# A change to a kernel

A Trainium2 kernel in raw Bass. Each change is traced through the code before it is run; then its result is given, and at the end why.

## The inputs

From the reference program:

~~~python
kernel_name = 'mk_decoder_preln_d1_seqx_r2_8773e6'
~~~

The reference program's inputs, by name, type and shape:

~~~text
x: float32 [8, 100, 512]
ctx_1024: float32 [8, 722, 512]
mask_SxS2_ik0: int32 [100, 722]
L0_attn_Wg: float32 [512, 512]
L0_attn_bg: float32 [512]
L0_attn_Wv: float32 [512, 512]
L0_attn_bv: float32 [512]
L0_attn_Wd: float32 [512, 512]
L0_attn_bd: float32 [512]
L0_xattn_Wq: float32 [512, 512]
L0_xattn_Wk: float32 [512, 512]
L0_xattn_Wv: float32 [512, 512]
L0_ffn_w_gate: float32 [2048, 512]
L0_ffn_w_up: float32 [2048, 512]
L0_ffn_w_down: float32 [512, 2048]
~~~

## The kernel

This version passes the check below. Parts that the changes do not touch are left out, as marked.

~~~python
from contextlib import ExitStack
import concourse.bass as bass
from concourse import mybir
ALU = mybir.AluOpType
ACT = mybir.ActivationFunctionType
AX = mybir.AxisListType
F32 = mybir.dt.float32
BF16 = mybir.dt.bfloat16
I16 = mybir.dt.int16
I32 = mybir.dt.int32
U8 = mybir.dt.uint8
F32R = mybir.dt.float32r
P = 128
# ... lines 14 to 16 left out
def decoder_layer(nc, x, ctx_rows, ctx_cols, mask, WgT, bg, WvT, bv, WdT, bd, Wq, Wk, WxvT,
                  w_gateT, w_upT, w_downT, out):
    B, S, D = x.shape
    T = ctx_rows.shape[1]
    I = w_gateT.shape[1]
    KD = D // P
    KI = I // P
    HB = B // 2
    NT = B - 1
    SMALL = HB - 1
    ROWS = [P] * NT
    ROWS[SMALL] = B * S - (NT - 1) * P
    GROUPS = P // ROWS[SMALL]
    START = [sum(ROWS[:t]) for t in range(NT + 1)]
    assert GROUPS == 4 and all(START[t] < S * (t + 1) < START[t + 1] for t in range(NT))
    CUT = START[SMALL]
    HALF = [CUT, B * S - CUT]
    TILES = [range(0, SMALL), range(SMALL, NT)]
    PAD = P - ROWS[SMALL]
    TT = (T + P - 1) // P
    TR = T - (TT - 1) * P
    TH = T // 2
    NC = I // 512
    QC = I * D // P // 2048
    SCALE = float(D) ** -0.5
    assert T % 2 == 0 and TH < 512 and max(HALF) <= 512
    ROW_PARTS = ((P, 0, 3), (P, 3, TT - 1), (TR, TT - 1, TT))
# ... lines 44 to 50 stand in the diff
        def sb(name, shape, dt):
            return ctx.enter_context(nc.sbuf_tensor(name, shape, dt))
        def sem(name):
            return ctx.enter_context(nc.semaphore(name))
        w_gate = sb("w_gate", [P, KD, I], BF16)
        w_up = sb("w_up", [P, KD, I], BF16)
        w_down = sb("w_down", [P, KI, D], BF16)
        x1 = sb("x1", [P, NT, D], F32)
        maskbias = sb("maskbias", [P, T], F32)
        ident = sb("ident", [P, P], F32)
        ident_b = sb("ident_b", [P, P], BF16)
        ones = sb("ones", [P, P], F32)
        sel = sb("sel", [P, GROUPS, P // GROUPS], F32)
# ... lines 64 to 78 left out
        am, ra, s127, fac, cf0, hm, ha, hr, hsc = (col[:, i:i + 1] for i in range(5, 14))
        sg, cf, fo = ([col[:, i:i + 1], col[:, i + 1:i + 2]] for i in (14, 16, 18))
# ... lines 81 to 110 left out
        r_raw = region(32768)
# ... lines 112 to 150 left out
        ctx_raw = [r_w.at("ctx_raw0", [P, TT, D], F32)]
        ctxT_lo = r_w.at("ctxT_lo", [P, KD, T], F32R, over=r_w.start)
        ctx_lo = [r_w.at("ctx_lo0", [P, TT, D], F32R, over=ctx_at)]
# ... lines 154 to 157 left out
        ctx_hi = r_w.at("ctx_hi", [P, TT, D], F32R)
# ... lines 159 to 173 left out
        ys = r_m.at("ys", [P, D], F32)
        yT_hi = [r_m.at(f"yT_hi{i}", [P, KD, P], F32R) for i in range(2)]
        yT_lo = [r_m.at(f"yT_lo{i}", [P, KD, P], F32R) for i in range(2)]
# ... lines 177 to 183 stand in the diff
        part = hid[:, 512:512 + D]
        hidT = r_raw.at("hidT", [P, KI, P], BF16)
        res = [r_raw.at(f"res{i}", [P, D], F32) for i in range(2)]
# ... lines 187 to 189 left out
        psS = ctx.enter_context(nc.psum_tensor("psS", [P, 2, 512], F32))
        bank = [psS[:, 0, :], psS[:, 1, :]]
        bank += [ctx.enter_context(nc.psum_tensor(f"bank{i}", [P, 512], F32))[:, :] for i in range(2, 8)]
        psT, psY = bank[6], bank[7]
        psTb, psTi = psT.bitcast(BF16), psT.bitcast(I16)
# ... lines 195 to 205 left out
        stored = [sem(f"stored{i}") for i in range(2)]
# ... lines 207 to 217 left out
        hT_ready = sem("hT_ready")
# ... lines 219 to 229 left out
        tanh_ready = sem("tanh_ready")
# ... lines 231 to 236 left out
        sel_step = sem("sel_step")
        sel_ready = sem("sel_ready")
        scan_turned = sem("scan_turned")
        x1_ready = sem("x1_ready")
        wabs = sem("wabs")
        wabs_v = sem("wabs_v")
        wall_ready = sem("wall_ready")
        wstep = sem("wstep")
# ... lines 245 to 247 left out
        q_mm = sem("q_mm")
# ... lines 249 to 251 left out
        ctxT_hi_ready = [sem(f"ctxT_hi_ready{i}") for i in range(2)]
# ... lines 253 to 258 stand in the diff
        p_ready = sem("p_ready")
        p_turned = sem("p_turned")
        PT_hi_ready = sem("PT_hi_ready")
        PT_ready = sem("PT_ready")
# ... lines 263 to 279 left out
        up_mm = sem("up_mm")
        t_ready = sem("t_ready")
        pg_ready = sem("pg_ready")
        up_copied = sem("up_copied")
        hid_ready = sem("hid_ready")
        hid_ready_p = sem("hid_ready_p")
        hq_step = sem("hq_step")
        small_step = sem("small_step")
        max_last_ready = sem("max_last_ready")
        hsc_ready = sem("hsc_ready")
        hqi_ready = sem("hqi_ready")
        hqi_ready_a = sem("hqi_ready_a")
        hid_turned = sem("hid_turned")
        hidT_ready = sem("hidT_ready")
        part_mm = sem("part_mm")
        part_ready = sem("part_ready")
        down_mm = sem("down_mm")
# ... lines 297 to 308 stand in the diff
                return over_down[:, c * 2048:(c + 1) * 2048]
# ... lines 310 to 314 left out
        def gu_bank(f, c):
            if f == NT - 1:
                return ((bank[0], bank[1]), (bank[2], bank[4]), (bank[3], bank[5]), (bank[0], bank[1]))[c]
            return bank[2 + c % 2], bank[4 + c % 2]
        def h3_bank(f):
            return bank[0] if f == NT - 1 else bank[2]
        def piece(n):
# ... lines 322 to 330 stand in the diff
            if n != SMALL:
                return t[:, :, over]
            return t.rearrange("p k (g r) -> p k g r", g=GROUPS)[:, :, :, over]
# ... lines 334 to 338 left out
        def y_parts(b):
            cut = START[b] - b * S if b > 0 else 0
            parts = []
            if b > 0:
                parts.append((b - 1, slice(ROWS[b - 1] - cut, ROWS[b - 1]), slice(0, cut)))
            if b < NT:
# ... lines 345 to 351 stand in the diff
            return t.bitcast(F32)
        block = ctx.enter_context(nc.Block())
        @block.sync
        def _(sp):
# ... lines 356 to 389 left out
            def next_cols(b, hf):
                sp.wait_ge(s_mm[hf], 1 if b == 2 else b)
                load_cols(ctxT_raw, b, hf, ctxT_in[hf])
            def next_rows(b):
# ... lines 394 to 399 stand in the diff
            for par in range(2):
                sp.sem_inc(stored[par], 16)
            sp.wait_ge(sru_mm, 6 * KD)
# ... lines 403 to 421 left out
                next_cols(b + 2, 1)
# ... lines 423 to 429 stand in the diff
            pool.memset(ident_b[:, :], 0.0).then_inc(id_zero, 1)
# ... lines 431 to 450 left out
            def cols_lo(b, hf):
                t0, t1 = TW[hf]
                pool.wait_ge(ctxT_hi_ready[hf], b - WHOLE + 1)
                pool.tensor_tensor(ctxT_lo[:, :, t0:t1], ctxT_raw[:, :, t0:t1], as_f32(ctxT_hi[:, :, t0:t1]),
# ... lines 455 to 460 stand in the diff
                                       ALU.subtract).then_inc(ctx_ready, 1)
# ... lines 462 to 496 left out
        def _(pe):
            pe.wait_ge(consts, 2)
            def mm3(dst, w_hi, w_lo, x_hi, x_lo, start, stop):
                pe.matmul(dst, w_lo, x_hi, start=start, stop=False)
# ... lines 501 to 507 stand in the diff
                    t = pe.transpose(bk[:, k * w:(k + 1) * w], hst[n % 2][0:w, cols_of(k)], ident[0:w, 0:w])
                t.then_inc(h_turned, 1)
            def m_product(k):
                pe.wait_ge(*((qk_in[k], 32) if k == 0 else (qk_ready, 2 * k)))
                for t in range(KD):
                    if k == 0:
                        mm = pe.matmul(bank[t][:, 0:D], w_q[:, k, cols_of(t)], w_k[:, k, :], start=True, stop=False)
                    else:
                        mm = mm3(bank[t][:, 0:D], qk_hi[:, k - 1, 0, cols_of(t)], w_q_lo[:, k, cols_of(t)],
# ... lines 517 to 519 left out
            def sru(j, i0=0, i1=3, k0=0, k1=KD):
                h, e = divmod(j, KD)
                for i in range(i0, i1):
# ... lines 523 to 526 left out
                    elif h == 0:
                        pe.wait_ge(w_ready_p, 3 * (e - 1) + i + 1)
                    if j < 2:
# ... lines 530 to 537 stand in the diff
                    if k1 == KD:
                        mm.then_inc(sru_mm, 1)
            def turn_scan(j):
                h, e = divmod(j, KD)
                bk = bank[6 + e % 2]
                pe.wait_ge(scan_ready, j + 1)
# ... lines 544 to 557 stand in the diff
                    if h == 0:
# ... lines 559 to 568 stand in the diff
                pe.matmul(wall[m], ones[:, :], wsum[:, m, :], start=True, stop=True).then_inc(wall_ready, 1)
            for _ in range(16):
                pe.matmul(psT[:, 0:P], ident[:, :], ident[:, :], start=True, stop=True)
# ... lines 572 to 579 left out
            pe.wait_ge(hT_ready, SMALL)
            for j in range(2 * KD - 1):
                if j == KD:
# ... lines 583 to 603 stand in the diff
            turn_rows(NT + 2)
# ... lines 605 to 612 stand in the diff
                    if b == 1:
                        pe.wait_ge(ctxT_whole_in[hf], 16)
                    elif b < WHOLE:
                        pe.wait_ge(ctxT_in[hf], 16 * (b // 2 + 1))
                    else:
# ... lines 618 to 625 stand in the diff
                    if b == 0:
                        pe.wait_ge(q_ready, k + 1)
                    if b < WHOLE:
                        mm = pe.matmul(psS[0:S, hf, 0:t1 - t0], qT[:, k, b * S:(b + 1) * S], ctxT_whole[b][:, k, t0:t1],
                                       start=(k == 0), stop=(k == KD - 1))
                    else:
                        mm = mm3(psS[0:S, hf, 0:t1 - t0], qs_hi[b % 2][:, k, :], qs_lo[b % 2][:, k, :],
# ... lines 633 to 643 left out
            def pv(b, parts=(0, 1, 2)):
                if 0 in parts:
# ... lines 646 to 650 left out
                    if b < WHOLE:
# ... lines 652 to 659 stand in the diff
                        else:
                            mm = mm3(psY[0:S, :], PT_hi[0:r, j, :], PT_lo[0:r, j, :], ctx_hi[0:r, j, :], ctx_lo[b % 2][0:r, j, :],
# ... lines 662 to 678 left out
            def turn_q3(f, prev):
                n = ROWS[f]
                pe.wait_ge(q3_ready, f + 1)
                if prev:
                    pe.wait_ge(hidT_ready, 2 * f)
                elif f == 0:
                    pe.wait_ge(yT_ready, 3)
# ... lines 686 to 707 stand in the diff
                f, n = SMALL, ROWS[SMALL]
                pe.wait_ge(h3T_ready, f + 1)
# ... lines 710 to 716 stand in the diff
                pe.wait_ge(hqi_ready, SMALL + 1)
                for k in range(512 // P):
                    t = pe.transpose(to.bitcast(BF16)[:, cols_of(k)], hqi[:, cols_of(k)].bitcast(BF16), ident_b[:, :])
                t.then_inc(hid_turned, 2)
# ... lines 721 to 733 left out
            def turn_hid(f, half, to):
                n = ROWS[f]
                pe.wait_ge(*((hqi_ready_a, f - NT + 3) if half == 1 and f >= NT - 2 else (hqi_ready, f + 1)))
                if half == 1 and f < NT - 2:
                    pe.wait_ge(yT_ready, 2 * (f + 2) + 1)
                for i in range(KI // 2):
                    k = half * KI // 2 + i
                    t = pe.transpose(to.bitcast(BF16)[:, i * n:(i + 1) * n], hqi[0:n, cols_of(k)].bitcast(BF16), ident_b[0:n, 0:n])
                t.then_inc(hid_turned, 1)
            def down(f, to, k0=0, k1=KI):
                n = ROWS[f]
# ... lines 745 to 758 stand in the diff
                    down(f - 1, bank[5])
                scores(b + 1, 0, 0, KD - 1)
# ... lines 761 to 766 left out
                else:
                    for c in range(NC):
                        gate_up(f, c)
                pv(b)
# ... lines 771 to 790 stand in the diff
            q_rows(1, KD // 2, KD)
            pv(0)
            scores(1, 0)
            turn_y(0)
# ... lines 795 to 802 stand in the diff
            pe.wait_ge(wx_ready, 1)
# ... lines 804 to 818 stand in the diff
            turn_p(b)
            turn_hid(f - 1, 1, psT)
# ... lines 821 to 824 left out
            down(f - 1, bank[5], KI // 2, KI - 5)
            pe.wait_ge(h3T_ready, f + 1)
# ... lines 827 to 844 stand in the diff
                h = half_of(n)
                act.wait_ge(h_turned, n + 1)
                act.activation(hT_hi[h][:, :, piece(n)[2]], turned(n), ACT.Copy).then_inc(hT_hi_ready, 1)
# ... lines 848 to 870 left out
            def weight_abs(m, c):
                if c == 0:
                    act.wait_ge(raw_in[m], 16 if m != 1 else 16 * QC)
                if m == 2 and c == 0:
                    act.wait_ge(rounded, QC + 1)
                if m == 2 and c >= 2:
                    act.wait_ge(wabs, ABS_COUNT[m] - 4 + c - 1)
                act.activation(tern_chunk(m, c % 2 if m == 2 else c), raw_chunk(m, c), ACT.Abs, accum_out=wsum[:, m, c:c + 1]).then_inc(wabs, 1)
# ... lines 879 to 890 left out
            for j in range(2 * KD - 1):
# ... lines 892 to 900 left out
# ... lines 901 to 907 stand in the diff
            rows_hi(NT + 1)
# ... lines 909 to 914 stand in the diff
                act.wait_ge(s_mm[hf], b)
                act.activation(ctxT_hi[:, :, t0:t1], ctxT_raw[:, :, t0:t1], ACT.Copy).then_inc(ctxT_hi_ready[hf], 1)
# ... lines 917 to 928 left out
            def softmax(b, first=False):
                act.wait_ge(nmax_ready, b + 1)
                if not first:
                    act.wait_ge(p_turned, b)
                act.activation(pr[0:S, :], sm[0:S, :], ACT.Exp, bias=nmax, scale=SCALE, accum_out=rsum).then_inc(p_ready, 1)
# ... lines 934 to 941 left out
            def scale_y(b, first=False):
                act.wait_ge(pv_mm, b + 1)
                act.wait_ge(rinv_ready, b + 1)
                if not first:
                    act.wait_ge(y_turned, b)
                act.activation(ys[0:S, :], psY[0:S, :], ACT.Copy, scale=rinv).then_inc(ys_ready, 1)
            def y_hi(b):
                act.wait_ge(y_turned, b + 1)
                if b >= 2:
                    act.wait_ge(xv_mm, b - 1)
                for t, cols, here in y_parts(b):
                    act.activation(in_groups(yT_hi[t % 2], t, cols), for_groups(psT[:, 0:KD * S].rearrange("p (k s) -> p k s", k=KD)[:, :, here], t),
                                   ACT.Copy).then_inc(yT_hi_ready, 1)
            def tanh_gate(f, c, par, first=False):
                if c == 0:
                    act.wait_ge(sg_ready, f + 1)
                act.wait_ge(gate_mm, NC * f + c + 1)
                if not (first and c < 2):
                    act.wait_ge(pg_ready, NC * f + c - 1)
                act.activation(tt[c % 2][:, :], gu_bank(f, c)[0], ACT.Tanh, scale=sg[par]).then_inc(t_ready, NC if f == SMALL else 1)
            def copy_up(n):
                f, c = BY_POOL[n]
                if n == 0:
                    act.wait_ge(s_mm[1], B)
                act.wait_ge(up_mm, NC * f + c + 1)
                if n >= 2:
                    act.wait_ge(hid_ready_p, n - 1)
                act.activation(ups[n % 2][0:ROWS[f], :], gu_bank(f, c)[1][0:ROWS[f], :], ACT.Copy).then_inc(up_copied, 1)
            def round_second(f, src):
# ... lines 971 to 973 left out
                act.activation(hqi[0:n, I // 2:I], src[0:n, I // 2:I], ACT.Copy, scale=hsc[0:n, :]).then_inc(hqi_ready_a, 1)
            def copy_hid(f, half, at):
                act.wait_ge(hid_turned, 2 * f + half + 1)
# ... lines 977 to 985 stand in the diff
                act.activation(hidT[:, 0:512 // P, :], at.bitcast(I16)[:, 0:512].rearrange("p (k s) -> p k s", s=P),
                               ACT.Copy).then_inc(hidT_ready, 2)
            def copy_part(at):
                act.wait_ge(part_mm, 1)
# ... lines 990 to 996 stand in the diff
# ... lines 997 to 999 left out
# ... lines 1000 to 1014 stand in the diff
                    softmax(b + 1)
                    copy_hid(f, 0, bank[3])
# ... lines 1017 to 1049 left out
            y_hi(2)
            for c in range(1, NC):
# ... lines 1052 to 1058 stand in the diff
            p_hi(b)
# ... lines 1060 to 1080 stand in the diff
                rows, t, _ = piece(b)
# ... lines 1082 to 1131 left out
            def add_scan(j):
                h, e = divmod(j, KD)
                dve.wait_ge(scan_turned, j + 1)
                t0, t1 = TILES[h].start, TILES[h].stop
                if j == KD:
                    dve.wait_ge(copies_in, 16 * (GROUPS - 1))
                bk = bank[6 + e % 2][:, 0:(t1 - t0) * P].rearrange("s (t e) -> s t e", e=P)
                v = x1[:, t0:t1, cols_of(e)]
                dve.scalar_tensor_tensor(v, bk, 0.5, v, ALU.mult, ALU.add).then_inc(x1_ready, 1)
            def weight_abs(m, c):
                dve.wait_ge(raw_in[m], 16 if m != 1 else 16 * QC)
                dve.tensor_reduce(wsum[:, m, c:c + 1], raw_chunk(m, c), AX.X, ALU.add, apply_absolute_value=True).then_inc(wabs_v, 1)
# ... lines 1144 to 1189 left out
            for j in range(2 * KD - 1):
                if j == KD + 1:
# ... lines 1192 to 1202 stand in the diff
                    normalise(SMALL + 2)
                    rows_lo(SMALL + 1)
                    normalise(SMALL + 3)
                    weight_abs(0, 2)
                if j == 1:
                    rows_lo(SMALL + 2)
                    rows_lo(SMALL + 3)
                if j == 2:
                    add_scan(0)
                if 2 <= j < 2 * KD - 2:
# ... lines 1213 to 1222 stand in the diff
            rows_lo(NT + 2)
# ... lines 1224 to 1269 left out
            def ln3_mean(f, par):
                n, n0 = P, LN3 * f
                dve.wait_ge(x2_ready, f + 1)
                dve.bn_stats(stats[0:n, 0, :], x2[par][0:n, :]).then_inc(ln3_step, 1)
                dve.wait_ge(ln3_step, n0 + 1)
# ... lines 1275 to 1287 stand in the diff
                dve.tensor_scalar(am[0:n, :], am[0:n, :], CLIP_EPS, None, ALU.max).then_inc(ln3_step, 1)
                dve.wait_ge(ln3_step, n0 + 4)
# ... lines 1290 to 1299 left out
                dve.tensor_scalar(cf0[0:n, :], fac[0:n, :], gu_inv[0:n, 0:1], 0.5, ALU.mult, ALU.mult).then_inc(ln3_step, 1)
                dve.wait_ge(ln3_step, n0 + 8)
                dve.tensor_scalar(cf[par][0:n, :], cf0[0:n, :], fac[0:n, :], None, ALU.mult).then_inc(ln3_step, 1)
# ... lines 1303 to 1311 stand in the diff
                hc = hid[0:n, c * 512:(c + 1) * 512]
                dve.wait_ge(t_ready, NC * f + c + 1)
                dve.scalar_tensor_tensor(hc, tt[c % 2][0:n, :], 1.0, gu_bank(f, c)[0][0:n, :], ALU.add, ALU.mult).then_inc(pg_ready, 1)
# ... lines 1315 to 1333 left out
            def scale_small(f, par):
# ... lines 1335 to 1344 left out
                dve.wait_ge(hq_step, n0 + 2)
                dve.reciprocal(hr[:, :], ha[:, :]).then_inc(hq_step, 1)
                dve.wait_ge(hq_step, n0 + 3)
# ... lines 1348 to 1356 stand in the diff
                dve.wait_ge(hid_ready, NC * f + c + 1)
                dve.tensor_reduce(hm4[0:n, c:c + 1], hid[0:n, c * 512:(c + 1) * 512], AX.X, ALU.max,
                                  apply_absolute_value=True).then_inc(hq_step, 1)
            def last_gate(f, c):
                n = ROWS[f]
                dve.wait_ge(t_ready, NC * f + c + 1)
                if f == NT - 1 and c == 0:
                    dve.wait_ge(s_mm[1], B)
                dve.scalar_tensor_tensor((hid_last if f == NT - 1 else hid)[0:n, c * 512:(c + 1) * 512], tt[c % 2][0:n, :], 1.0,
                                         gu_bank(f, c)[0][0:n, :], ALU.add, ALU.mult).then_inc(pg_ready, 1)
# ... lines 1367 to 1376 left out
            def hidden_scale(f, par):
# ... lines 1378 to 1386 left out
                dve.wait_ge(hq_step, n0 + 2)
                dve.reciprocal(hr[0:n, :], ha[0:n, :]).then_inc(hq_step, 1)
# ... lines 1389 to 1394 stand in the diff
                hidden_scale(f, par)
                dve.wait_ge(hsc_ready, f + 1)
# ... lines 1397 to 1410 left out
            def result(f, at=bank[5]):
                n, par = ROWS[f], f % 2
                dve.wait_ge(down_mm, f + 1)
                dve.wait_ge(hq_step, HQ * f + (HQ - NC if f == NT - 1 else HQ))
                dve.wait_ge(stored[par], 16 * (f // 2 + 1))
                dve.scalar_tensor_tensor(res[par][0:n, :], at[0:n, :], fo[par][0:n, :], x2[par][0:n, :], ALU.mult, ALU.add).then_inc(res_ready, 1)
# ... lines 1417 to 1419 left out
            def both(b, f):
# ... lines 1421 to 1424 left out
                result(f - 1)
# ... lines 1426 to 1431 stand in the diff
                    hidden_all(f)
# ... lines 1433 to 1446 left out
            rows_lo(n + 1)
# ... lines 1448 to 1457 stand in the diff
            weight_round(1, 2)
# ... lines 1459 to 1465 left out
            dve.wait_ge(wx_hi_ready, 1)
# ... lines 1467 to 1472 stand in the diff
            softmax_max(1, 1)
# ... lines 1474 to 1495 left out
            b, f, last = B - 1, NT - 2, NT - 1
# ... lines 1497 to 1501 left out
            y_lo(b, 0)
# ... lines 1503 to 1540 stand in the diff
    from concourse import mybir as _mybir
# ... lines 1542 to 1575 left out
~~~

## The check

Each version is built for the chip and then run in the instruction-level simulator with its race detector on. The run must end, and the outputs must be finite and agree with the reference within bounds. A version can fail by a data race, a semaphore race, a deadlock, NaN or inf, wrong values, a read of memory that it has not written, or a refusal by the build. The simulator fills memory that was never written with NaN and refuses most reads of bytes that still belong to an earlier tile.

## Change 1, to the kernel above

~~~diff
--- before.py
+++ after.py
@@ -44,7 +44,6 @@
     ABS_AT = {1: [(0, 0), (0, 1)], 2: [(0, 3), (1, 0), (1, 1)], 3: [(1, 2), (1, 3)]}
     ABS_COUNT = [3, 7, 11]
     ROUND_AT = {2: [(0, 0), (0, 1)], 3: [(0, 2), (0, 3)], 4: [(1, 0)], 5: [(1, 1)]}
-    TOTAL_AT = {3: 0, 5: 1}
     WHOLE = 3
     assert QC == 4 and KD == 4 and HB == 4
     with ExitStack() as ctx:
@@ -177,7 +176,7 @@
         r_raw.back()
         x2 = [r_raw.at(f"x2{i}", [P, D], F32) for i in range(2)]
         q3i = r_raw.at("q3i", [P, D], I16)
-        h3T = r_raw.at("h3T", [P, KD, P], BF16)
+        h3T = [r_raw.at(f"h3T{i}", [P, KD, P], BF16) for i in range(2)]
         tt = [r_raw.at(f"tt{i}", [P, 512], F32) for i in range(2)]
         hid = r_raw.at("hid", [P, I], F32)
         hqi = r_raw.at("hqi", [P, I], I16)
@@ -253,6 +252,7 @@
         ctxT_ready = [sem(f"ctxT_ready{i}") for i in range(2)]
         ctx_hi_ready = sem("ctx_hi_ready")
         ctx_ready = sem("ctx_ready")
+        ctx_ready_v = sem("ctx_ready_v")
         s_mm = [sem(f"s_mm{i}") for i in range(2)]
         sm_ready = sem("sm_ready")
         nmax_ready = sem("nmax_ready")
@@ -297,12 +297,14 @@
         res_ready = sem("res_ready")
         passed = sem("passed")
         LN3 = 9
+        HID_PARTS = [0, KI // 4, KI // 2]
         HQ = NC + 4
         TW = [(0, T // 2 + T // 2 % 2), (T // 2 + T // 2 % 2, T)]
         PT_PARTS = ((0, P, 3), (3, P, TT - 4), (TT - 1, TR, 1))
-        BY_POOL = [(NT - 2, 2), (NT - 2, 3), (NT - 1, 0), (NT - 1, 1), (NT - 1, 2)]
+        BY_POOL = [(NT - 2, 0), (NT - 2, 1), (NT - 2, 2), (NT - 2, 3), (NT - 1, 0), (NT - 1, 1), (NT - 1, 2)]
+        LAST_PART = (SMALL + 2, 2)
         tern = [w_gate, w_up, w_down]
-        wall = [bank[5][:, 0:QC], bank[5][:, 0:QC], psT[:, 0:QC]]
+        wall = [bank[7][:, CUT:CUT + QC], bank[5][:, 0:QC], psT[:, 0:QC]]
         over_down = w_down[:, :, :].rearrange("p a b -> p (a b)").bitcast(F32)
         def raw_chunk(m, c):
             if m == 1 and c < 2:
@@ -322,9 +324,11 @@
             t = n % NT
             c0 = START[t] - (CUT if t >= SMALL else 0)
             return slice(0, ROWS[t]), t, slice(c0, c0 + ROWS[t])
+        def turn_bank(n):
+            return bank[6 + (n + n // NT) % 2]
         def turned(n):
             w = ROWS[n % NT]
-            return bank[6 + n % 2][:, 0:KD * w].rearrange("p (k s) -> p k s", k=KD)
+            return turn_bank(n)[:, 0:KD * w].rearrange("p (k s) -> p k s", k=KD)
         def half_of(n):
             return int(n % NT >= SMALL)
         def in_groups(t, n, over):
@@ -345,7 +349,7 @@
                 parts.append((b, slice(0, S - cut), slice(cut, S)))
             return parts
         def p_bank(b, i):
-            return bank[2 + i] if b == 1 else bank[i]
+            return bank[2 + i] if b in (1, 2) else bank[i]
         def cols_of(e):
             return slice(e * P, (e + 1) * P)
         def as_f32(t):
@@ -394,6 +398,13 @@
                 sp.wait_ge(pv_mm, b - 1)
                 load_rows(ctx_raw[b % 2], b)
             def store(f):
+                if f == NT - 1:
+                    for half in range(2):
+                        over = slice(half * D // 2, (half + 1) * D // 2)
+                        sp.wait_ge(res_ready, f + half + 1)
+                        sp.dma_start(out.rearrange("b s d -> (b s) d")[START[f]:START[f + 1], over],
+                                     res[f % 2][0:ROWS[f], over]).then_inc(stored[f % 2], 16)
+                    return
                 sp.wait_ge(res_ready, f + 1)
                 sp.dma_start(out.rearrange("b s d -> (b s) d")[START[f]:START[f + 1], :],
                              res[f % 2][0:ROWS[f], :]).then_inc(stored[f % 2], 16)
@@ -423,7 +434,7 @@
             for f in range(B - 5, NT):
                 store(f)
             for par in range(2):
-                sp.wait_ge(stored[par], 16 * ((NT + 1 - par) // 2 + 1))
+                sp.wait_ge(stored[par], 16 * ((NT + 1 - par) // 2 + 1 + int(par == (NT - 1) % 2)))
         @block.gpsimd
         def _(pool):
             pool.memset(ident[:, :], 0.0).then_inc(id_zero, 1)
@@ -455,6 +466,8 @@
                                    ALU.subtract).then_inc(ctxT_ready[hf], 1)
             def rows_lo(b, par, parts=(0, 1, 2)):
                 for n in parts:
+                    if (b, n) == LAST_PART:
+                        continue
                     r, j0, j1 = ROW_PARTS[n]
                     pool.wait_ge(ctx_hi_ready, 3 * (b - WHOLE) + n + 1)
                     pool.tensor_tensor(ctx_lo[par][0:r, j0:j1, :], ctx_raw[par][0:r, j0:j1, :], as_f32(ctx_hi[0:r, j0:j1, :]),
@@ -501,7 +514,7 @@
                 pe.matmul(dst, w_hi, x_lo, start=False, stop=False)
                 return pe.matmul(dst, w_hi, x_hi, start=False, stop=stop)
             def turn_rows(n):
-                bk = bank[6 + n % 2]
+                bk = turn_bank(n)
                 w = ROWS[n % NT]
                 pe.wait_ge(h_ready, n + 1)
                 for k in range(KD):
@@ -530,8 +543,8 @@
                         pe.wait_ge(m_ready, min(3 * j + i + 1, KD))
                     elif k0 == 0:
                         pe.wait_ge(tanh_ready, 3 * (j - 2) + i + 1)
-                    if i == 2 and j in TOTAL_AT:
-                        pe.wait_ge(wstep, 3 * TOTAL_AT[j] + 1)
+                    if i == 2 and j == 5:
+                        pe.wait_ge(wstep, 4)
                     for k in range(k0, k1):
                         mm = mm3(bank[3 * (j % 2) + i][:, 0:HALF[h]], w_hi[:, i, k, cols_of(e)], w_lo[:, i, k, cols_of(e)],
                                  hT_hi[h][:, k, :], hT_lo[h][:, k, :], k == 0, k == KD - 1)
@@ -544,14 +557,14 @@
                 if j < 2:
                     pe.wait_ge(hT_ready, NT - e % 2)
                 elif j >= 2 * KD - 2:
-                    pe.wait_ge(hT_ready, NT + 2 + e % 2)
+                    pe.wait_ge(hT_ready, NT + 3 - e % 2)
                 elif j >= 2:
                     pe.wait_ge(x1_ready, j - 1)
                 for i, n in enumerate(TILES[h]):
                     stop = PAD + piece(n)[2].stop
                     t = pe.transpose(bk[:, cols_of(i)], scanT[:, e, stop - P:stop], ident[:, :])
                 t.then_inc(scan_turned, 1)
-            def q_rows(h, t0, t1):
+            def q_rows(h, t0, t1, k0=0, k1=KD):
                 if t0 == 0:
                     pe.wait_ge(hT_ready, NT + TILES[h].stop)
                 for t in range(t0, t1):
@@ -559,10 +572,11 @@
                         pe.wait_ge(tanh_ready, 3 * (2 * KD - 2) + t + 1)
                     elif t == 0:
                         pe.wait_ge(q_ready, KD)
-                    for k in range(KD):
+                    for k in range(k0, k1):
                         mm = mm3(bank[2 * h + t][:, 0:HALF[h]], M_hi[:, k, cols_of(t)], M_lo[:, k, cols_of(t)],
                                  hT_hi[h][:, k, :], hT_lo[h][:, k, :], k == 0, k == KD - 1)
-                    mm.then_inc(q_mm, 1)
+                    if k1 == KD:
+                        mm.then_inc(q_mm, 1)
             def weight_total(m):
                 pe.wait_ge(wabs, ABS_COUNT[m])
                 pe.wait_ge(wabs_v, 1)
@@ -583,21 +597,26 @@
                     pe.wait_ge(hT_ready, NT)
                 sru(j, 0, 1)
                 if j == 3:
+                    sru(j, 1, 2)
                     turn_scan(0)
                     turn_scan(1)
-                if j in TOTAL_AT:
-                    pe.wait_ge(tanh_ready, 3 * (j - 2) + 3)
-                    weight_total(TOTAL_AT[j])
-                sru(j, 1, 3)
+                    weight_total(0)
+                    sru(j, 2, 3)
+                else:
+                    if j == 5:
+                        pe.wait_ge(tanh_ready, 3 * (j - 2) + 3)
+                        weight_total(1)
+                    sru(j, 1, 3)
                 if j == 1 or j == 2:
                     for n in (SMALL + 2 * j - 2, SMALL + 2 * j - 1):
                         pe.wait_ge(hT_ready, n - 1)
                         turn_rows(n)
                 elif j > 2:
                     turn_scan(j - 1)
-            pe.wait_ge(x1_ready, KD + 2)
+            pe.wait_ge(x1_ready, KD + 1)
             turn_rows(NT)
             sru(2 * KD - 1, 0, 1)
+            pe.wait_ge(x1_ready, KD + 2)
             turn_rows(NT + 1)
             sru(2 * KD - 1, 1, 2)
             pe.wait_ge(hT_ready, NT + 1)
@@ -605,8 +624,10 @@
             sru(2 * KD - 1, 2, 3)
             turn_scan(2 * KD - 2)
             q_rows(0, 0, 1)
+            q_rows(0, 1, 2, 0, KD // 2)
             turn_scan(2 * KD - 1)
-            q_rows(0, 1, KD)
+            q_rows(0, 1, 2, KD // 2, KD)
+            q_rows(0, 2, KD)
             def scores(b, hf, k0=0, k1=KD):
                 t0, t1 = TW[hf]
                 if k0 == 0:
@@ -618,8 +639,11 @@
                         pe.wait_ge(ctxT_ready[hf], b - WHOLE + 1)
                 if k0 == 0 and b == 2:
                     pe.wait_ge(sm_ready, 3 + hf)
-                elif k0 == 0 and hf == 0 and b > 0:
-                    pe.wait_ge(*((PT_hi_ready, 3 * b) if b <= WHOLE else (PT_ready, 3 * (b - WHOLE))))
+                elif k0 == 0 and hf == 0 and b in (1, WHOLE):
+                    if b == 1:
+                        pe.wait_ge(PT_hi_ready, 3)
+                elif k0 == 0 and hf == 0 and b > WHOLE:
+                    pe.wait_ge(PT_ready, 3 * (b - WHOLE))
                 if k0 == 0 and hf == 0 and b >= WHOLE:
                     pe.wait_ge(qs_ready, b - WHOLE + 1)
                 for k in range(k0, k1):
@@ -652,8 +676,10 @@
                         pe.wait_ge(ctx_in[b % 2], 32 * (b // 2 + 1))
                 for n in parts:
                     r, j0, j1 = ROW_PARTS[n]
-                    if b >= WHOLE:
-                        pe.wait_ge(ctx_ready, 3 * (b - WHOLE) + n + 1)
+                    if (b, n) == LAST_PART:
+                        pe.wait_ge(ctx_ready_v, 1)
+                    elif b >= WHOLE:
+                        pe.wait_ge(ctx_ready, 3 * (b - WHOLE) + n + (0 if b > LAST_PART[0] else 1))
                     for j in range(j0, j1):
                         if b < WHOLE:
                             mm = pe.matmul(psY[0:S, :], PT_whole[0:r, j, :], ctx_whole[b][0:r, j, :], start=(j == 0), stop=(j == TT - 1))
@@ -686,22 +712,27 @@
                 for k in range(KD):
                     t = pe.transpose(psTb[:, k * n:(k + 1) * n], q3i[0:n, cols_of(k)].bitcast(BF16), ident_b[0:n, 0:n])
                 t.then_inc(q3_turned, 1)
-            def gate_up(f, c):
+            def gate_up(f, c, halfway=None):
                 n, first, last = ROWS[f], f == 0, f == NT - 1
                 if first and c == 0:
                     pe.wait_ge(tern_ready, 2 * QC)
                 if c == 0:
                     pe.wait_ge(h3T_ready, f + 1)
-                if c >= 2 and not last:
+                if c >= 2 and f < NT - 2:
                     pe.wait_ge(hid_ready, NC * f + c - 1)
+                elif c >= 2 and not last:
+                    pe.wait_ge(pg_ready, NC * f + c - 1)
+                    pe.wait_ge(up_copied, c - 1)
                 if c >= 1 and last:
                     pe.wait_ge(pg_ready, NC * f + c - 2)
-                    pe.wait_ge(up_copied, c)
+                    pe.wait_ge(up_copied, c + 2)
                 for i, (w, done) in enumerate(((w_gate, gate_mm), (w_up, up_mm))):
                     if c == 1 and i == 1 and not (first or last):
                         pe.wait_ge(res_ready, f)
                     for k in range(KD):
-                        mm = pe.matmul(gu_bank(f, c)[i][0:n, :], h3T[:, k, 0:n], w[:, k, c * 512:(c + 1) * 512],
+                        if halfway is not None and i == 1 and k == KD // 2:
+                            halfway()
+                        mm = pe.matmul(gu_bank(f, c)[i][0:n, :], h3T[f % 2][:, k, 0:n], w[:, k, c * 512:(c + 1) * 512],
                                        start=(k == 0), stop=(k == KD - 1))
                     mm.then_inc(done, 1)
             def gate_up_small():
@@ -710,7 +741,7 @@
                 for i, (w, done) in enumerate(((w_gate, gate_mm), (w_up, up_mm))):
                     for k in range(KD):
                         for g in range(GROUPS):
-                            mm = pe.matmul(gu_bank(f, 0)[i][g * n:(g + 1) * n, :], h3T[:, k, 0:n], w[:, k, g * 512:(g + 1) * 512],
+                            mm = pe.matmul(gu_bank(f, 0)[i][g * n:(g + 1) * n, :], h3T[f % 2][:, k, 0:n], w[:, k, g * 512:(g + 1) * 512],
                                            start=(k == 0), stop=(k == KD - 1))
                     mm.then_inc(done, NC)
             def turn_hid_small(to):
@@ -745,14 +776,28 @@
                 if f == 0:
                     pe.wait_ge(tern_ready, 3 * QC)
                 for i in range(k0, k1):
-                    if i % (KI // 2) == 0:
+                    if f == NT - 2 and i in HID_PARTS:
+                        pe.wait_ge(hidT_ready, 2 * f + HID_PARTS.index(i) + 1)
+                    elif i % (KI // 2) == 0:
                         pe.wait_ge(hidT_ready, 2 * f + 1 + i // (KI // 2))
                     mm = pe.matmul(to[0:n, :], hidT[:, i, 0:n], w_down[:, i, :], start=(i == 0), stop=(i == KI - 1))
                 if k1 == KI:
                     mm.then_inc(down_mm, 1)
+            def down_last(to):
+                n = ROWS[NT - 1]
+                for half in range(2):
+                    over = slice(half * D // 2, (half + 1) * D // 2)
+                    for i in range(KI):
+                        if half == 0 and i in HID_PARTS:
+                            pe.wait_ge(hidT_ready, 2 * (NT - 2) + 3 + HID_PARTS.index(i) + 1)
+                        mm = pe.matmul(to[0:n, over], hidT[:, i, 0:n], w_down[:, i, over], start=(i == 0), stop=(i == KI - 1))
+                    mm.then_inc(down_mm, 1)
             def both(b, f):
                 turn_p(b)
+                if b == WHOLE:
+                    turn_hid(f - 1, 0, bank[3])
                 if f - 1 == SMALL:
+                    turn_hid_small(bank[3])
                     down_small(bank[5])
                 else:
                     turn_hid(f - 1, 1, psT)
@@ -771,20 +816,22 @@
                 scores(b + 1, 1, 0, KD // 2)
                 turn_y(b)
                 scores(b + 1, 1, KD // 2, KD)
-                if f == SMALL:
-                    turn_hid_small(bank[3])
-                else:
+                if f != SMALL:
                     turn_hid(f, 0, bank[3])
                 xv(b - 1)
+            n = NT + SMALL
             scores(0, 0, 0, KD - 1)
-            for n in (NT + SMALL, NT + SMALL + 1):
-                pe.wait_ge(x1_ready, 2 * KD)
-                turn_rows(n)
+            pe.wait_ge(x1_ready, 2 * KD)
+            turn_rows(n)
             scores(0, 0, KD - 1, KD)
-            for n in (NT + SMALL + 2, NT + SMALL + 3):
-                pe.wait_ge(hT_ready, n - 1)
-                turn_rows(n)
-            scores(0, 1)
+            turn_rows(n + 1)
+            scores(0, 1, 0, 1)
+            pe.wait_ge(hT_ready, n + 1)
+            turn_rows(n + 2)
+            scores(0, 1, 1, 2)
+            pe.wait_ge(hT_ready, n + 2)
+            turn_rows(n + 3)
+            scores(0, 1, 2, KD)
             q_rows(1, 0, KD // 2)
             weight_total(2)
             turn_p(0)
@@ -795,8 +842,9 @@
             scores(1, 1)
             scores(2, 0)
             turn_p(1)
+            scores(2, 1, 0, 1)
             pv(1)
-            scores(2, 1, 0, KD // 2)
+            scores(2, 1, 1, KD // 2)
             pe.wait_ge(yT_ready, 1)
             turn_y(1)
             scores(2, 1, KD // 2, KD)
@@ -804,15 +852,15 @@
             xv(0)
             turn_p(2)
             scores(3, 0)
-            pv(2)
+            pv(2, (0, 1))
             turn_q3(0, False)
+            pv(2, (2,))
             gate_up(0, 0)
             turn_y(2)
             for c in range(1, NC):
                 gate_up(0, c)
             scores(3, 1)
             xv(1)
-            turn_hid(0, 0, bank[3])
             for b in range(3, B - 1):
                 both(b, b - 2)
             b, f, last = B - 1, NT - 2, NT - 1
@@ -827,18 +875,19 @@
             turn_y(b)
             down(f - 1, bank[5], KI - 5, KI)
             xv(last)
-            for c in range(NC):
+            for c in range(NC - 1):
                 gate_up(f, c)
-            turn_q3(last, False)
+            gate_up(f, NC - 1, lambda: turn_q3(last, False))
             for c in range(NC):
                 gate_up(last, c)
-            pe.wait_ge(pg_ready, NC * last + 2)
-            turn_hid(f, 0, bank[2])
+            turn_hid(f, 0, psY)
             turn_hid(f, 1, psT)
-            down(f, psY)
+            pe.wait_ge(up_copied, 6)
+            down(f, bank[4])
             turn_hid(last, 0, bank[3])
             turn_hid(last, 1, psT)
-            down(last, bank[5])
+            pe.wait_ge(up_copied, 7)
+            down_last(bank[5])
         @block.scalar
         def _(act):
             def rows_hi(n):
@@ -901,7 +950,6 @@
                 if j == 2 * KD - 2:
                     rows_hi(NT)
                     weight_abs(2, 0)
-                    weight_abs(2, 1)
                 for m, c in ABS_AT.get(j, ()):
                     weight_abs(m, c)
             sru_tanh(2 * KD - 1, 0, 1)
@@ -909,6 +957,7 @@
             sru_tanh(2 * KD - 1, 1, 2)
             rows_hi(NT + 2)
             sru_tanh(2 * KD - 1, 2, 3)
+            weight_abs(2, 1)
             def cols_hi(b, hf):
                 t0, t1 = TW[hf]
                 act.wait_ge(ctxT_in[hf], 16 * b)
@@ -977,9 +1026,16 @@
                 n = ROWS[f]
                 if half == 0 and f > 0:
                     act.wait_ge(down_mm, f)
-                act.activation(hidT[:, half * KI // 2:(half + 1) * KI // 2, 0:n],
-                               at.bitcast(I16)[:, 0:KI // 2 * n].rearrange("p (k s) -> p k s", s=n),
-                               ACT.Copy).then_inc(hidT_ready, 1)
+                k0, pieces = half * KI // 2, 2 if f >= NT - 2 and half == 0 else 1
+                w = KI // 2 // pieces
+                for i in range(pieces):
+                    act.activation(hidT[:, k0 + i * w:k0 + (i + 1) * w, 0:n],
+                                   at.bitcast(I16)[:, i * w * n:(i + 1) * w * n].rearrange("p (k s) -> p k s", s=n),
+                                   ACT.Copy).then_inc(hidT_ready, 1)
+            def round_small():
+                act.wait_ge(hsc_ready, SMALL + 1)
+                act.wait_ge(hid_turned, 2 * SMALL)
+                act.activation(hqi[:, 0:512], hid[:, 0:512], ACT.Copy, scale=hsc).then_inc(hqi_ready, 1)
             def copy_hid_small(at):
                 act.wait_ge(hid_turned, 2 * SMALL + 2)
                 act.wait_ge(down_mm, SMALL)
@@ -990,7 +1046,10 @@
                 act.activation(part, at, ACT.Copy).then_inc(part_ready, 1)
             def both(b, f):
                 p_hi(b)
+                if b == WHOLE:
+                    copy_hid(f - 1, 0, bank[3])
                 if f - 1 == SMALL:
+                    copy_hid_small(bank[3])
                     copy_part(bank[5])
                 else:
                     copy_hid(f - 1, 1, psT)
@@ -1000,15 +1059,19 @@
                 cols_hi(b + 1, 1)
                 for c in range(1 if f == SMALL else NC):
                     tanh_gate(f, c, f % 2)
+                if f == SMALL:
+                    scale_y(b)
+                    round_small()
+                    y_hi(b)
+                    cols_hi(b + 2, 0)
+                    softmax(b + 1)
+                    return
                 if b < B - 2:
                     cols_hi(b + 2, 0)
                 scale_y(b)
                 y_hi(b)
                 if b < B - 2:
-                    if f == SMALL:
-                        copy_hid_small(bank[3])
-                    else:
-                        copy_hid(f, 0, bank[3])
+                    copy_hid(f, 0, bank[3])
                     softmax(b + 1)
                 else:
                     ctx_rows_hi(b + 1, (0,))
@@ -1052,7 +1115,6 @@
                 tanh_gate(0, c, 0, first=True)
             cols_hi(4, 0)
             softmax(3)
-            copy_hid(0, 0, bank[3])
             for b in range(3, B - 1):
                 both(b, b - 2)
             b, f, last = B - 1, NT - 2, NT - 1
@@ -1060,21 +1122,18 @@
             copy_hid(f - 1, 1, psT)
             scale_y(b)
             y_hi(b)
-            tanh_gate(f, 0, f % 2)
-            tanh_gate(f, 1, f % 2)
-            for c in range(2, NC):
+            for c in range(NC):
                 tanh_gate(f, c, f % 2)
-                copy_up(c - 2)
+                copy_up(c)
             for c in range(NC):
                 tanh_gate(last, c, last % 2)
                 if c < NC - 1:
-                    copy_up(c + 2)
+                    copy_up(NC + c)
             round_second(f, hid)
-            copy_hid(f, 0, bank[2])
+            copy_hid(f, 0, psY)
             copy_hid(f, 1, psT)
             round_second(last, hid_last)
             copy_hid(last, 0, bank[3])
-            copy_hid(last, 1, psT)
         @block.vector
         def _(dve):
             def ln_stats(n, b):
@@ -1192,11 +1251,10 @@
                     dve.wait_ge(rstd_ready, 3)
                     normalise(NT)
                 if j == 2 * KD - 2:
-                    add_scan(j - 1)
                     rows_lo(NT)
                     normalise(NT + 2)
-                if j + 1 in TOTAL_AT:
-                    weight_scale(TOTAL_AT[j + 1])
+                if j == 4:
+                    weight_scale(1)
                 sru_scan(j)
                 if j == 0:
                     rows_lo(SMALL)
@@ -1213,10 +1271,13 @@
                     add_scan(j - 1)
                 if j == KD + 1:
                     normalise(NT + 1)
+                    add_scan(j)
                 if j == KD:
                     dve.wait_ge(x1_ready, KD)
                     for b in TILES[0]:
                         ln_stats(NT + b, b)
+                if j == 2:
+                    weight_scale(0)
                 for m, c in ROUND_AT.get(j, ()):
                     weight_round(m, c)
             rows_lo(NT + 1)
@@ -1275,13 +1336,19 @@
                 dve.sem_inc(passed, 1)
                 dve.bn_aggr(mv[0:n, 0, :], stats[0:n, 0, :]).then_inc(mv3_ready, 1)
             def ln3_quant(f, par):
+                ln3_norm(f, par)
+                ln3_round(f, par)
+            def ln3_norm(f, par):
                 n, n0 = P, LN3 * f
                 h3 = h3_bank(f)
                 if f == 0:
-                    dve.wait_ge(PT_hi_ready, 6)
+                    dve.wait_ge(PT_hi_ready, 9)
                 dve.wait_ge(rstd3_ready, f + 1)
                 dve.tensor_scalar(h3[0:n, :], x2[par][0:n, :], mv[0:n, 0, 0:1], rstd[0:n, 0:1],
                                   ALU.subtract, ALU.mult).then_inc(ln3_step, 1)
+            def ln3_round(f, par):
+                n, n0 = P, LN3 * f
+                h3 = h3_bank(f)
                 dve.wait_ge(ln3_step, n0 + 2)
                 dve.tensor_reduce(am[0:n, :], h3[0:n, :], AX.X, ALU.max, apply_absolute_value=True).then_inc(ln3_step, 1)
                 dve.wait_ge(ln3_step, n0 + 3)
@@ -1303,9 +1370,9 @@
             def copy_q3(f):
                 n = ROWS[f]
                 dve.wait_ge(q3_turned, f + 1)
-                if f > 0:
-                    dve.wait_ge(up_mm, NC * f)
-                dve.tensor_scalar(h3T[:, :, 0:n], psTi[:, 0:KD * n].rearrange("p (k s) -> p k s", k=KD), 127.0, -128.0,
+                if f > 1:
+                    dve.wait_ge(up_mm, NC * (f - 1))
+                dve.tensor_scalar(h3T[f % 2][:, :, 0:n], psTi[:, 0:KD * n].rearrange("p (k s) -> p k s", k=KD), 127.0, -128.0,
                                   ALU.min, ALU.max).then_inc(h3T_ready, 1)
             def hidden(f, c, maxima=True):
                 n = ROWS[f]
@@ -1348,9 +1415,6 @@
                 dve.tensor_scalar(hsc[:, :], hr[:, :], cf[par], 127.0, ALU.mult, ALU.mult).then_inc(hsc_ready, 1)
             def quant_small(f, par):
                 scale_small(f, par)
-                dve.wait_ge(hsc_ready, f + 1)
-                dve.wait_ge(hid_turned, 2 * f)
-                dve.tensor_scalar(hqi[:, 0:512], hid[:, 0:512], hsc[:, :], None, ALU.mult).then_inc(hqi_ready, 1)
                 down_scale(f, par)
             def hidden_max(f, c):
                 n = ROWS[f]
@@ -1389,6 +1453,8 @@
                 dve.wait_ge(hq_step, n0 + 3)
                 if last:
                     dve.wait_ge(hqi_ready_a, 1)
+                if f == SMALL + 1:
+                    dve.wait_ge(hqi_ready, f)
                 dve.tensor_scalar(hsc[0:n, :], hr[0:n, :], cf[par][0:n, :], 127.0, ALU.mult, ALU.mult).then_inc(hsc_ready, 1)
             def round_hidden(f, par):
                 n = ROWS[f]
@@ -1426,6 +1492,10 @@
                 softmax_max(b + 1, 0)
                 softmax_inv(b)
                 if f == SMALL:
+                    r, j0, j1 = ROW_PARTS[LAST_PART[1]]
+                    dve.wait_ge(ctx_hi_ready, 3 * (b - WHOLE) + 3)
+                    dve.tensor_tensor(ctx_lo[b % 2][0:r, j0:j1, :], ctx_raw[b % 2][0:r, j0:j1, :], as_f32(ctx_hi[0:r, j0:j1, :]),
+                                      ALU.subtract).then_inc(ctx_ready_v, 1)
                     hidden_small(f)
                     quant_small(f, f % 2)
                 else:
@@ -1448,10 +1518,6 @@
             normalise(n + 3)
             rows_lo(n + 2)
             rows_lo(n + 3)
-            dve.tensor_reduce(sel[:, 0, :], ident[:, :].rearrange("p (g r) -> p r g", g=GROUPS), AX.X, ALU.add).then_inc(sel_step, 1)
-            dve.wait_ge(sel_step, 1)
-            dve.tensor_scalar(sel[:, 1:GROUPS, :], sel[:, 0:1, :].to_broadcast([P, GROUPS - 1, P // GROUPS]), 1.0, None,
-                              ALU.mult).then_inc(sel_ready, 1)
             dve.wait_ge(mask_ready, 1)
             softmax_max(0, 0, first=True)
             softmax_max(0, 1, first=True)
@@ -1467,6 +1533,10 @@
             dve.tensor_tensor(wx_lo[:, :, :], wx_raw[:, :, :], as_f32(wx_hi[:, :, :]), ALU.subtract).then_inc(wx_ready, 1)
             dve.wait_ge(wstep, 9)
             dve.tensor_tensor(gu_inv[:, :], winv[:, 0:1], winv[:, 1:2], ALU.mult).then_inc(wstep, 1)
+            dve.tensor_reduce(sel[:, 0, :], ident[:, :].rearrange("p (g r) -> p r g", g=GROUPS), AX.X, ALU.add).then_inc(sel_step, 1)
+            dve.wait_ge(sel_step, 1)
+            dve.tensor_scalar(sel[:, 1:GROUPS, :], sel[:, 0:1, :].to_broadcast([P, GROUPS - 1, P // GROUPS]), 1.0, None,
+                              ALU.mult).then_inc(sel_ready, 1)
             dve.wait_ge(wstep, 10)
             softmax_max(1, 0)
             y_lo(0, 0)
@@ -1503,38 +1573,49 @@
             result(f - 1)
             dve.wait_ge(res_ready, f)
             ln3_stats(last, last % 2)
-            hidden(f, 0)
-            hidden(f, 1, maxima=False)
-            ln3_quant(last, last % 2)
+            last_gate(f, 0)
+            ln3_norm(last, last % 2)
+            last_gate(f, 1)
+            ln3_round(last, last % 2)
             copy_q3(last)
-            hidden_max(f, 0)
             last_gate(f, 2)
-            hidden_max(f, 1)
+            last_max(0)
             last_gate(f, 3)
+            last_max(1)
             last_gate(last, 0)
-            last_max(0)
-            last_max(1)
-            last_gate(last, 1)
+            last_max(2)
+            last_max(3)
             hidden_scale(f, f % 2)
-            last_max(2)
-            last_gate(last, 2)
             round_first(f, hid)
             down_scale(f, f % 2)
+            last_gate(last, 1)
+            last_gate(last, 2)
+            last_max(4)
             last_gate(last, 3)
-            last_max(3)
+            last_max(5)
             c, n = NC - 1, ROWS[last]
             hc = hid_last[0:n, c * 512:(c + 1) * 512]
             dve.wait_ge(pg_ready, NC * last + c + 1)
             dve.wait_ge(up_mm, NC * last + c + 1)
             dve.tensor_tensor(hc, hc, gu_bank(last, c)[1][0:n, :], ALU.mult).then_inc(hid_ready, 1)
-            last_max(4)
-            dve.wait_ge(hid_ready, NC * f + 3)
+            last_max(6)
+            dve.wait_ge(hid_ready, NC * f + 1)
             dve.tensor_reduce(hm4_last[0:n, c:c + 1], hc, AX.X, ALU.max, apply_absolute_value=True).then_inc(max_last_ready, 1)
             hidden_scale(last, last % 2)
             round_first(last, hid_last)
             down_scale(last, last % 2)
-            result(f, psY)
-            result(last)
+            result(f, bank[4])
+            dve.wait_ge(hid_turned, 2 * last + 2)
+            dve.wait_ge(down_mm, last)
+            dve.tensor_scalar(hidT[:, KI // 2:KI, 0:n], psTi[:, 0:KI // 2 * n].rearrange("p (k s) -> p k s", s=n), 1.0, None,
+                              ALU.mult).then_inc(hidT_ready, 1)
+            dve.wait_ge(hq_step, HQ * last + HQ - NC)
+            dve.wait_ge(stored[last % 2], 16 * (last // 2 + 1))
+            for half in range(2):
+                over = slice(half * D // 2, (half + 1) * D // 2)
+                dve.wait_ge(down_mm, last + half + 1)
+                dve.scalar_tensor_tensor(res[last % 2][0:n, over], bank[5][0:n, over], fo[last % 2][0:n, :],
+                                         x2[last % 2][0:n, over], ALU.mult, ALU.add).then_inc(res_ready, 1)
 def kernel(**inputs):
     import numpy as _np
     import concourse.bacc as _bacc
~~~

### Trace

1. Hunks in order.
 - `TOTAL_AT` is removed, and `h3T` becomes two buffers.
 - `ctx_ready_v`, `HID_PARTS` and `LAST_PART` appear. `BY_POOL` grows to 7, and `wall[0]` moves to bank 7 at column `CUT`.
 - `turn_bank` is added, and `p_bank` covers b=2.
 - The last store becomes two half stores on `stored[0]`, with a larger final wait.
 - pool `rows_lo` skips one part.
 - PE: `sru` and `q_rows` are split, a wait in `turn_scan` and the j=3 order change, and score and `pv` waits change. `gate_up` gains `halfway`, `down` gains part waits, and `down_last` is new.
 - ACT: `weight_abs(2, 1)` moves, `copy_hid` gets pieces, `round_small` is new, `copy_hid(last, 1, psT)` goes, and `copy_up` runs 7 times.
 - DVE: `add_scan` moves, `ln3_quant` is split, `sel` moves, the tail is reordered, half of `hidT` is copied here, and there are two half results.

2. Constants. `KD == 4` and `HB == 4` give B=8, NT=7, SMALL=3, D=512. `GROUPS == 4` gives 32 rows for the small tile, so B*S = 800 and S = 100. START is 0,128,256,384,416,544,672,800, and CUT=384. `QC == 4` gives I=2048, so NC=4, KI=16 and HID_PARTS=[0,4,8].

3. Space: the second `h3T` is 4*128*2 = 1024 bytes per partition in `r_raw` (32768). x2 4096, q3i 1024, h3T 2048, tt 4096, hid 8192, hqi 4096, hidT 4096 and res 4096 make 31744. Lines 187 to 189 are left out, and 1024 bytes remain of the region. No overflow appears in the printed lines.

4. `wall[0]` is bank 7, columns 384 to 387. At j=3 PE runs `turn_scan(1)` into bank 7 columns 0 to 383, then `weight_total(0)`. Does the total overlap the scan? In bytes, no. It waits only for `wabs` and `wabs_v`, while DVE `add_scan(1)` reads columns 0 to 383 after `scan_turned` 2. So a PE write and a DVE read of one bank are unordered. The Trainium skill's PSUM page states that two engines on one bank and quadrant collide even at disjoint columns. Whether this detector judges by bank or by bytes is not shown, so this stays a possible B. The next write of these columns, in a h=1 scan, comes after `weight_scale(0)`, issued on DVE at j=2. Its wait lines are unseen.

5. `sru(3, 2, 3)`: `i == 2 and j == 5` drops the j=3 wait. With the wall out of bank 5, nothing remains there to protect.

6. Last gates, f=6. c=1 uses banks 2 and 4, held before by f=5 c=2. It waits `pg_ready` 4*6+1-2 = 23 and `up_copied` 3, and f=5 c=2 is entry 2 of BY_POOL, thus the third copy. c=2 (banks 3 and 5) waits `up_copied` 4, and c=3 (banks 0 and 1) waits 5, which is last c=0. `down(f, bank[4])` waits 6, and `down_last(bank[5])` waits 7. These agree.

7. `h3T[f % 2]`: `copy_q3(f)` writes slot f%2 after `up_mm` 4*(f-1), so every matmul of f-2, which ended at that count, is complete. The `halfway` call turns q3 of tile 6 in the middle of the up group of f=5. It writes psT, not the open up bank, so no `first_mm` clears that group's bits.

8. Stores. `stored[0]` gets 16 at the start, 48 for f=0,2,4 and 32 for the two halves of f=6, 96 in all. The final wait is 16*(4+1+1)=96. The result waits 16*(3+1)=64, before either half store.

9. `hqi_ready`: ACT `round_small` now makes increment 4, where DVE makes the others. Could DVE's increment for f=4 stand in for it? `if f == SMALL + 1: dve.wait_ge(hqi_ready, f)` makes DVE wait for 4 first, so the two producers are ordered. `ctx_ready_v` likewise has its own name, and the later counts fall by one: for b=6, n=0 wants 3*3+0 = 9, and the pool posted 3+3+2 = 8 before it.

10. `hidT_ready`. Tiles 0 to 4 give 2 each, 10 in all. `copy_hid` with `f >= NT - 2 and half == 0` makes two pieces, so f=5 gives 2+1, to 13. `down(5)` waits 11, 12 and 13 and matches. For f=6 ACT `copy_hid(last, 0, bank[3])` posts two increments, and the third is now on DVE: `dve.tensor_scalar(hidT[:, KI // 2:KI, 0:n], ...).then_inc(hidT_ready, 1)`. `down_last` waits 14 before block 0, 15 before block 4 and 16 before block 8.

11. Can DVE's increment meet the wait for 14? DVE waits `hid_turned` 14 and `down_mm` 6. ACT waits `hid_turned` 13 and `down_mm` 6. `hid_turned` 14 comes from PE's `turn_hid(last, 1, psT)`, which waits `hqi_ready_a` 2 from ACT's `round_second(last)`; that precedes ACT's copy and says nothing of it. PE's next wait is `up_copied` 7, also posted earlier. DVE's own `result(f, bank[4])` waits `down_mm`, `hq_step` and `stored`, none of them posted by ACT's copies of tile 6. So no printed line puts DVE's increment after either ACT piece.

12. With ACT slow and DVE quick, the count reaches 14 by DVE. PE then starts `matmul(to[0:n, over], hidT[:, 0, 0:n], ...)` while ACT has not written blocks 0 to 3, and those bytes still hold tile 5. In the usual timing ACT's first piece lands first, but the wait does not name its producer. This is a wait that different increments can meet, unlike step 9, where a wait was added.

13. Halves of the last result: `down_last` posts `down_mm` 7 after columns 0 to 255 of bank 5, DVE reads those, and PE writes columns 256 to 511 of the same bank meanwhile. The bytes are disjoint, but the bank is shared as in step 4. Half 1's `start` clears bits over the whole bank, but half 0 is complete, so values hold. `res_ready` 7 and 8 match the two store waits.

14. `sel` is now built after the `wstep` 9 wait. Its reader is the small tile's path, with `sel_ready` as the only printed semaphore; its wait line is left out.

15. Weighing. The firmest fault is in steps 10 to 12: `hidT_ready` is raised by ACT and DVE without order, while waits 14 and 15 need ACT's pieces. The same gap can be reported as a data race on `hidT`, and the shared bank of step 4 could bring B earlier if banks are judged whole. The forecast is a semaphore race, with a data race next.

Verdict before the run: it fails with a semaphore race (chance of passing: 17 in 100).

### Result

The version failed with a data race.

~~~text
PsumBankConflict: PSUM bank conflict (core 0): DVE READ(bank7) and the earlier PE WRITE(bank7) both use PSUM bank 7, partitions 0-31, and nothing orders them: the earlier instruction is PE instruction #223 and engine DVE is only synchronized with PE instructions through #222.
Prior Instruction I-635 :  PE Matmult wait:S[wabs_v]>=1 out=[dt.float32@bank7_set+384:[[512, 128], [1, 4]]] in=[dt.float32@wsum_set:[[12, 128], [1, 4]], dt.float32@ones_set:[[128, 128], [1, 128]]] start_tensor_calc=True stop_tensor_calc=True tile_size=(128, 128) tile_position=(0, 0)  update:S[wall_ready]++1
Current Instruction I-2667 : DVE TensorScalarPtr wait:S[scan_turned]>=2 out=[dt.float32@x1_set+128:[[3584, 128], [512, 3], [1, 128]]] in=[dt.float32@bank7_set:[[512, 128], [1, 384]], 0.5, dt.float32@x1_set+128:[[3584, 128], [512, 3], [1, 128]]] op0=AluOpType.mult reverse0=False op1=AluOpType.add reverse1=False apply_transpose=False is_tensor_scalar_addr=False is_scalar_tensor_tensor=True is_tensor_tensor_scan=False negate_second_output=False  update:S[x1_ready]++1
~~~

## Trying a fix

Step 4 found this fault. The message's PE Matmult, #223, is `weight_total(0)` writing bank 7 from column 384, and its DVE instruction is `add_scan(1)` reading columns 0 to 383 after `scan_turned` 2. PE needs `x1_ready` 2 first. The unordered sharing of steps 10 and 13 is mended too.

~~~diff
--- before.py
+++ after.py
@@ -292,4 +292,5 @@
         hid_turned = sem("hid_turned")
         hidT_ready = sem("hidT_ready")
+        hidT_ready_v = sem("hidT_ready_v")
         part_mm = sem("part_mm")
         part_ready = sem("part_ready")
@@ -601,4 +602,5 @@
                     turn_scan(0)
                     turn_scan(1)
+                    pe.wait_ge(x1_ready, 2)
                     weight_total(0)
                     sru(j, 2, 3)
@@ -789,7 +791,9 @@
                     over = slice(half * D // 2, (half + 1) * D // 2)
                     for i in range(KI):
-                        if half == 0 and i in HID_PARTS:
+                        if half == 0 and i == KI // 2:
+                            pe.wait_ge(hidT_ready_v, 1)
+                        elif half == 0 and i in HID_PARTS:
                             pe.wait_ge(hidT_ready, 2 * (NT - 2) + 3 + HID_PARTS.index(i) + 1)
-                        mm = pe.matmul(to[0:n, over], hidT[:, i, 0:n], w_down[:, i, over], start=(i == 0), stop=(i == KI - 1))
+                        mm = pe.matmul(to[half][0:n, over], hidT[:, i, 0:n], w_down[:, i, over], start=(i == 0), stop=(i == KI - 1))
                     mm.then_inc(down_mm, 1)
             def both(b, f):
@@ -888,5 +892,5 @@
             turn_hid(last, 1, psT)
             pe.wait_ge(up_copied, 7)
-            down_last(bank[5])
+            down_last((bank[5], psY))
         @block.scalar
         def _(act):
@@ -1609,5 +1613,5 @@
             dve.wait_ge(down_mm, last)
             dve.tensor_scalar(hidT[:, KI // 2:KI, 0:n], psTi[:, 0:KI // 2 * n].rearrange("p (k s) -> p k s", s=n), 1.0, None,
-                              ALU.mult).then_inc(hidT_ready, 1)
+                              ALU.mult).then_inc(hidT_ready_v, 1)
             dve.wait_ge(hq_step, HQ * last + HQ - NC)
             dve.wait_ge(stored[last % 2], 16 * (last // 2 + 1))
@@ -1615,5 +1619,5 @@
                 over = slice(half * D // 2, (half + 1) * D // 2)
                 dve.wait_ge(down_mm, last + half + 1)
-                dve.scalar_tensor_tensor(res[last % 2][0:n, over], bank[5][0:n, over], fo[last % 2][0:n, :],
+                dve.scalar_tensor_tensor(res[last % 2][0:n, over], (bank[5], psY)[half][0:n, over], fo[last % 2][0:n, :],
                                          x2[last % 2][0:n, over], ALU.mult, ALU.add).then_inc(res_ready, 1)
 def kernel(**inputs):
~~~

`x1_ready` 2 puts the total after `add_scan(1)`, and `weight_scale(0)` stands behind that call on DVE, so no cycle forms. The last tile's second half moves to `psY`, which ACT has finished reading at `hidT_ready` 12. `hidT_ready_v` separates the DVE copy from the ACT pieces, whose waits stay 14 and 15. One semaphore is added. The main risk is another fault in the reordered parts that depends on left-out lines. Chance of passing: 76 in 100.

The patched version passed the check.

The pass confirms that the patched order satisfies the check; the patched version was not run on a chip. The wait on `x1_ready` cures the conflict and gives up the overlap of `weight_total(0)`, and of the PE work behind it, with the DVE read. Returning `wall[0]` to bank 5 with its old waits is another place to mend, and it would take back that part of the change. The `hidT_ready_v` and `psY` hunks were not tested alone, so neither is proven necessary.

## Why change 1 failed

The deciding rule is on the Trainium skill's PSUM page: bank and quadrant decide a collision, disjoint columns included. Before the change the total went to `bank[5][:, 0:QC]`, behind `tanh_ready` 3*1+3 = 6, and `wstep` 1 guarded that bank's reuse. If the accesses coincide, a chip raises `PSUM_COLLISION` and the read may be wrong.

The trace in hindsight. Step 4 found the pair, then left it "a possible B" because "Whether this detector judges by bank or by bytes is not shown". The page cited in that step decides by bank and quadrant. The total's own waits, on `wabs` and `wabs_v`, do not order it after `add_scan(1)`.

Step 15 went wrong in calling `hidT_ready` "the firmest fault". The j=3 pair is as unordered as that one, and it comes long before the last tile.

Steps 10 to 12 describe a real gap by the printed waits, though no run reached it. In the patched version DVE's increment goes to `hidT_ready_v`, and `down_last` waits for that at block 8. The shared bank of step 13 is also gone, since the halves use `bank[5]` and `psY`.

To carry over. When a small PSUM result is moved to spare columns of a bank that another engine reads or writes in the same quadrant, look for the semaphore waits that order the two accesses, because conflicts go by bank and quadrant. Rank an unordered pair early in the program above one in its tail.
